# A change to a kernel

A Trainium2 kernel in Tile for eight cores. Each change is traced through the code before it is run; then its result is given, and at the end why.

## The inputs

The reference program's inputs, by name, type and shape, before any split over the cores:

~~~text
x: bfloat16 [128, 128, 256]
adj: bfloat16 [128, 128, 128]
L0_gnn_w_se: bfloat16 [3, 256]
L0_gnn_b_se: bfloat16 [3]
L0_gnn_conv1_w: bfloat16 [256, 256, 1]
L0_gnn_bn1_g: bfloat16 [256]
L0_gnn_bn1_b: bfloat16 [256]
L0_gnn_bn1_m: bfloat16 [256]
L0_gnn_bn1_v: bfloat16 [256]
L0_gnn_conv2_w: bfloat16 [256, 256, 17]
L0_gnn_bn2_g: bfloat16 [256]
L0_gnn_bn2_b: bfloat16 [256]
L0_gnn_bn2_m: bfloat16 [256]
L0_gnn_bn2_v: bfloat16 [256]
L0_gnn_w_msg: bfloat16 [256, 256]
L0_gnn_b_msg: bfloat16 [256]
L0_gnn_w_ih: bfloat16 [768, 512]
L0_gnn_b_ih: bfloat16 [768]
L0_gnn_w_hh: bfloat16 [768, 256]
L0_gnn_b_hh: bfloat16 [768]
L1_gnn_W1: bfloat16 [5, 256, 512]
L1_gnn_b1: bfloat16 [5, 512]
L1_gnn_W2: bfloat16 [5, 512, 256]
L1_gnn_b2: bfloat16 [5, 256]
L1_gnn_fusion_w: bfloat16 [5]
~~~

## The kernel

This version passes the check below.

~~~python
import numpy as np
import ml_dtypes
import concourse.bass as bass
import concourse.tile as tile
from concourse import mybir
BF = mybir.dt.bfloat16
F32 = mybir.dt.float32
ALU = mybir.AluOpType
ACT = mybir.ActivationFunctionType
AX = mybir.AxisListType
RG = [list(range(8))]
EPS = 1e-5
GROUPS = [list(range(25)), list(range(9)), [0, 9, 10, 11, 12, 13, 14],
          [6, 7, 8, 12, 13, 14], [3, 4, 5, 9, 10, 11]]
GN = [25, 9, 7, 6, 6]
GOFF = [0, 100, 136, 164, 188, 212]
NC_ = 212
def input_shard_spec():
    ax = ("core_a", "core_b", "hbm")
    return {"x": (ax, None, None), "adj": (ax, None, None)}
def _tables():
    t = {}
    t["ident"] = np.eye(128)
    sel = np.zeros((128, NC_))
    for g, idx in enumerate(GROUPS):
        for j in range(4):
            for i, n in enumerate(idx):
                sel[32 * j + n, GOFF[g] + j * GN[g] + i] = 1
    t["sel"] = sel
    pm = np.zeros((128, 5, 32))
    for g, idx in enumerate(GROUPS):
        for j in range(4):
            for n in idx:
                pm[32 * j + n, g, idx] = 1
    t["pmask"] = pm.reshape(128, 160)
    t["eye32"] = np.tile(np.eye(32), (4, 1))
    bm = np.zeros((128, 4))
    for j in range(4):
        bm[32 * j:32 * j + 32, j] = 1
    t["bmask"] = bm
    g1 = np.zeros((128, 112))
    gid = np.array([g for g in range(1, 5) for _ in range(4 * GN[g])])
    g1[:112] = (gid[:, None] == gid[None, :])
    for g in range(1, 5):
        g1[111 + g] = gid == g
    t["g1"] = g1
    ind = np.zeros((128, 5))
    ind[np.arange(112), gid] = 1
    t["ind"] = ind
    sc0 = np.zeros((128, 128))
    sc0[:100] = sel[:, :100].T
    sc1 = np.zeros((128, 128))
    sc1[:112] = sel[:, 100:].T
    t["scat0"] = sc0
    t["scat1"] = sc1
    t["ones"] = np.ones((128, 128))
    off, o = {}, 0
    for k, v in t.items():
        off[k] = (o, v.shape[1])
        o += v.shape[1]
    return np.concatenate(list(t.values()), 1).astype(ml_dtypes.bfloat16), off
def kernel(tc, ins, outs):
    nc = tc.nc
    x, adj, out = ins["x"], ins["adj"], outs[0]
    MM, TR = nc.tensor.matmul, nc.tensor.transpose
    tab_np, toff = _tables()
    tab_d = nc.inline_tensor(tab_np, name="consttab")
    import contextlib
    st = contextlib.ExitStack()
    with st:
        P = st.enter_context(tc.sbuf_pool(name="persist", bufs=1))
        pp = st.enter_context(tc.psum_pool(name="pp", bufs=6))
        tp = st.enter_context(tc.psum_pool(name="tp", bufs=2))
        tab = P.tile([128, tab_np.shape[1]], BF, name="tab")
        nc.scalar.dma_start(out=tab[:, 0:128], in_=tab_d[:, 0:128])
        def T(k):
            o, w = toff[k]
            return tab[:, o:o + w]
        ident = T("ident")
        xt = P.tile([128, 4, 4, 256], BF, name="xt")
        xr = x.rearrange("(g j) n d -> j n g d", j=4)
        for c in range(4):
            for j in range(4):
                nc.sync.dma_start(out=xt[32 * j:32 * j + 32, c, :, :], in_=xr[j, 32 * c:32 * c + 32])
        vec = P.tile([64, 128], BF, name="vec")
        nc.vector.memset(vec[:], 0.0)
        vro = {}
        r = 0
        for nm, pat in (("L0_gnn_bn1_g", 2), ("L0_gnn_bn1_b", 2), ("L0_gnn_bn1_m", 2), ("L0_gnn_bn1_v", 2),
                        ("L0_gnn_bn2_g", 2), ("L0_gnn_bn2_b", 2), ("L0_gnn_bn2_m", 2), ("L0_gnn_bn2_v", 2),
                        ("L0_gnn_b_ih", 6), ("L0_gnn_b_hh", 6)):
            nc.gpsimd.dma_start(out=vec[r:r + pat, :], in_=ins[nm].rearrange("(a p) -> a p", p=128))
            vro[nm] = r
            r += pat
        nc.gpsimd.dma_start(out=vec[r:r + 6, :], in_=ins["L0_gnn_w_se"].rearrange("s (k p) -> (s k) p", p=128))
        vro["w_se"] = r
        r += 6
        nc.gpsimd.dma_start(out=vec[r:r + 20, :], in_=ins["L1_gnn_b1"].rearrange("g (m p) -> (g m) p", p=128))
        vro["b1"] = r
        r += 20
        msgb = P.tile([1, 2, 256], BF, name="msgb")
        for i in range(2):
            nc.gpsimd.dma_start(out=msgb[:, i, :], in_=ins["L0_gnn_b_msg"].rearrange("(o d) -> o d", o=1))
        bse = P.tile([128, 3], BF, name="bse")
        nc.gpsimd.dma_start(out=bse[:], in_=ins["L0_gnn_b_se"].rearrange("(o d) -> o d", o=1).broadcast_to([128, 3]))
        fw = P.tile([128, 5], BF, name="fw")
        nc.gpsimd.dma_start(out=fw[:], in_=ins["L1_gnn_fusion_w"].rearrange("(o d) -> o d", o=1).broadcast_to([128, 5]))
        nc.scalar.dma_start(out=tab[:, 128:], in_=tab_d[:, 128:])
        nat_cm = tc.sbuf_pool(name="nat", bufs=1)
        N = nat_cm.__enter__()
        wmsg_n = N.tile([128, 2, 256], BF, name="wmsg_n")
        nc.scalar.dma_start(out=wmsg_n[:], in_=ins["L0_gnn_w_msg"].rearrange("(a p) i -> p a i", p=128))
        c1_n = N.tile([128, 2, 256], BF, name="c1_n")
        nc.scalar.dma_start(out=c1_n[:], in_=ins["L0_gnn_conv1_w"].rearrange("(a p) i k -> p a (i k)", p=128))
        c2_n = N.tile([128, 2, 256, 17], BF, name="c2_n")
        for a in range(2):
            nc.scalar.dma_start(out=c2_n[:, a], in_=ins["L0_gnn_conv2_w"][128 * a:128 * a + 128])
        adj_n = N.tile([128, 16, 128], BF, name="adj_n")
        nc.sync.dma_start(out=adj_n[:], in_=adj.rearrange("b n m -> n b m"))
        whh_n = N.tile([128, 6, 256], BF, name="whh_n")
        nc.sync.dma_start(out=whh_n[:], in_=ins["L0_gnn_w_hh"].rearrange("(a p) i -> p a i", p=128))
        wih_n = N.tile([128, 6, 512], BF, name="wih_n")
        nc.sync.dma_start(out=wih_n[:], in_=ins["L0_gnn_w_ih"].rearrange("(a p) i -> p a i", p=128))
        adjP = P.tile([128, 4, 32], BF, name="adjP")
        ar = adj.rearrange("(g j) n m -> j n g m", j=4)
        for j in range(4):
            nc.gpsimd.dma_start(out=adjP[32 * j:32 * j + 32], in_=ar[j, 0:32, :, 0:32])
        w1 = P.tile([128, 5, 2, 512], BF, name="w1")
        nc.sync.dma_start(out=w1[:], in_=ins["L1_gnn_W1"].rearrange("g (k p) e -> p g k e", p=128))
        w2 = P.tile([128, 5, 4, 256], BF, name="w2")
        nc.sync.dma_start(out=w2[:], in_=ins["L1_gnn_W2"].rearrange("g (k p) e -> p g k e", p=128))
        mhalf = P.tile([128, 20], F32, name="mhalf")
        nc.gpsimd.memset(mhalf[:], -0.5)
        def rsqrt_eps(dst, var, n, shape_tmp):
            t = P.tile([128, n], F32, name=shape_tmp)
            nc.gpsimd.tensor_scalar(out=t[:], in0=var, scalar1=EPS, scalar2=None, op0=ALU.add)
            nc.gpsimd.tensor_tensor(out=dst, in0=t[:], in1=mhalf[:, 0:n], op=ALU.pow)
        hT = P.tile([128, 2, 16, 128], BF, name="hT")
        st6 = P.tile([128, 16, 6], F32, name="st6")
        mv = P.tile([128, 16, 2], F32, name="mv")
        rstd = P.tile([128, 16], F32, name="rstd")
        xn = N.tile([128, 4, 4, 256], BF, name="xn")
        for c in range(4):
            for g in range(4):
                nc.vector.bn_stats(out=st6[:, 4 * c + g, :], in_=xt[:, c, g, :])
            for g in range(4):
                nc.vector.bn_aggr(out=mv[:, 4 * c + g, :], in_=st6[:, 4 * c + g, :])
            rsqrt_eps(rstd[:, 4 * c:4 * c + 4], mv[:, 4 * c:4 * c + 4, 1], 4, f"rt{c}")
            for g in range(4):
                i = 4 * c + g
                nc.vector.tensor_scalar(out=xn[:, c, g, :], in0=xt[:, c, g, :], scalar1=mv[:, i, 0:1],
                                        scalar2=rstd[:, i:i + 1], op0=ALU.subtract, op1=ALU.mult)
            ps = tp.tile([128, 2, 4, 128], BF, name="tps", tag="tp")
            for k in range(2):
                for g in range(4):
                    TR(ps[:, k, g, :], xn[:, c, g, 128 * k:128 * k + 128], ident)
            nc.scalar.activation(out=hT[:, :, :, 32 * c:32 * c + 32],
                                 in_=ps[:].rearrange("p k g (j n) -> p k (g j) n", n=32), func=ACT.Relu)
        ps = tp.tile([128, 64], BF, name="vps", tag="tp")
        TR(ps[:], vec[:], ident[0:64, 0:64])
        vT = P.tile([128, 64], F32, name="vT")
        nc.vector.tensor_copy(vT[:], ps[:])
        wse = P.tile([128, 3, 2], BF, name="wse")
        nc.vector.tensor_copy(wse[:], vT[:, vro["w_se"]:vro["w_se"] + 6].rearrange("p (s k) -> p s k", k=2))
        bnv = P.tile([128, 4], F32, name="bnv")
        bni = P.tile([128, 4], F32, name="bni")
        for i, nm in enumerate(("L0_gnn_bn1_v", "L0_gnn_bn2_v")):
            nc.vector.tensor_copy(bnv[:, 2 * i:2 * i + 2], vT[:, vro[nm]:vro[nm] + 2])
        rsqrt_eps(bni[:], bnv[:], 4, "bnt")
        bsc = P.tile([128, 4], F32, name="bsc")
        bbi = P.tile([128, 4], F32, name="bbi")
        for i, q in enumerate(("L0_gnn_bn1_", "L0_gnn_bn2_")):
            s = slice(2 * i, 2 * i + 2)
            vv = lambda nm: vT[:, vro[q + nm]:vro[q + nm] + 2]
            nc.vector.tensor_mul(bsc[:, s], bni[:, s], vv("g"))
            nc.vector.tensor_mul(bbi[:, s], bsc[:, s], vv("m"))
            nc.vector.tensor_sub(bbi[:, s], vv("b"), bbi[:, s])
        brz = P.tile([128, 4], F32, name="brz")
        nc.vector.tensor_add(brz[:], vT[:, vro["L0_gnn_b_ih"]:vro["L0_gnn_b_ih"] + 4],
                             vT[:, vro["L0_gnn_b_hh"]:vro["L0_gnn_b_hh"] + 4])
        bin_ = vT[:, vro["L0_gnn_b_ih"] + 4:vro["L0_gnn_b_ih"] + 6]
        bhn = vT[:, vro["L0_gnn_b_hh"] + 4:vro["L0_gnn_b_hh"] + 6]
        b1T = vT[:, vro["b1"]:vro["b1"] + 20]
        flip = [0]
        def evac(dst, src):
            flip[0] ^= 1
            if flip[0]:
                nc.vector.tensor_copy(dst, src)
            else:
                nc.scalar.copy(dst, src)
        def wtrans(nat, na, nk, name):
            w = P.tile([128, nk, na * 128], BF, name=name)
            per = 8 // na if na <= 4 else 1
            for k0 in range(0, nk, per):
                kk = min(per, nk - k0)
                ps = tp.tile([128, kk, na * 128], BF, name="wps", tag="tp")
                for k in range(kk):
                    for a in range(na):
                        TR(ps[:, k, 128 * a:128 * a + 128], nat[:, a, 128 * (k0 + k):128 * (k0 + k) + 128], ident)
                evac(w[:, k0:k0 + kk, :], ps[:])
            return w
        c1T = wtrans(c1_n, 2, 2, "c1T")
        wmT = wtrans(wmsg_n, 2, 2, "wmT")
        c1p = P.tile([128, 2, 16, 144], BF, name="c1p")
        nc.gpsimd.memset(c1p[:, :, :, 0:8], 0.0)
        nc.gpsimd.memset(c1p[:, :, :, 136:144], 0.0)
        for m in range(2):
            for q in range(4):
                ps = pp.tile([128, 4, 128], F32, name="c1ps", tag="pp")
                for k in range(2):
                    MM(ps[:], c1T[:, k, 128 * m:128 * m + 128], hT[:, k, 4 * q:4 * q + 4, :], start=k == 0, stop=k == 1)
                nc.scalar.activation(out=c1p[:, m, 4 * q:4 * q + 4, 8:136], in_=ps[:], func=ACT.Relu,
                                     bias=bbi[:, m:m + 1], scale=bsc[:, m:m + 1])
        msg = P.tile([128, 16, 256], BF, name="msg")
        sps = tp.tile([128, 16, 3], F32, name="sps", tag="tp")
        ones = T("ones")
        for q in range(8):
            ps = pp.tile([128, 2, 256], F32, name="mps", tag="pp")
            MM(ps[:], ones[0:1, :], msgb[:], start=True, stop=False)
            for i in range(2):
                b = 2 * q + i
                for k in range(2):
                    MM(ps[:, i, :], hT[:, k, b, :], wmT[:, k, :], start=False, stop=(i == 1 and k == 1))
            nc.scalar.activation(out=msg[:, 2 * q:2 * q + 2, :], in_=ps[:], func=ACT.Relu)
        for b in range(16):
            for k in range(2):
                MM(sps[:, b, :], hT[:, k, b, :], wse[:, :, k], start=k == 0, stop=k == 1)
        sf = P.tile([128, 16, 3], F32, name="sf")
        nc.vector.tensor_tensor(out=sf[:], in0=sps[:], in1=bse[:].unsqueeze(1).broadcast_to([128, 16, 3]), op=ALU.add)
        AL = N.tile([128, 16, 32], BF, name="AL")
        AR = N.tile([128, 16, 32], BF, name="AR")
        nc.gpsimd.memset(AL[:], 0.0)
        nc.gpsimd.memset(AR[:], 0.0)
        nc.gpsimd.memset(AL[:, :, 5:7], -1.0)
        nc.gpsimd.memset(AR[:, :, 3:5], 1.0)
        nc.vector.tensor_copy(AR[:, :, 0:3], sf[:])
        nc.vector.tensor_scalar_mul(AL[:, :, 0:3], AR[:, :, 0:3], 2.0)
        s2 = P.tile([128, 16, 3], F32, name="s2")
        nc.vector.tensor_mul(s2[:], AR[:, :, 0:3], AR[:, :, 0:3])
        sq = P.tile([128, 16], F32, name="sq")
        nc.vector.reduce_sum(out=sq[:], in_=s2[:], axis=AX.X)
        sqh = AR[:, :, 5]
        nc.vector.tensor_copy(sqh, sq[:])
        sql = P.tile([128, 16], F32, name="sql")
        nc.vector.tensor_sub(sql[:], sq[:], sqh)
        nc.vector.tensor_copy(AR[:, :, 6], sql[:])
        nc.vector.tensor_scalar_mul(AL[:, :, 3:5], AR[:, :, 5:7], -1.0)
        ALT = N.tile([128, 4, 128], BF, name="ALT")
        ART = N.tile([128, 4, 128], BF, name="ART")
        ps = tp.tile([128, 2, 4, 128], BF, name="aps", tag="tp")
        for s, src in enumerate((AL, AR)):
            for g in range(4):
                TR(ps[:, s, g, :], src[:, 4 * g:4 * g + 4, :], ident)
        nc.vector.tensor_copy(ALT[:], ps[:, 0])
        nc.vector.tensor_copy(ART[:], ps[:, 1])
        E = N.tile([128, 4, 4, 128], BF, name="E")
        for j in range(4):
            ps = pp.tile([128, 4, 128], F32, name="eps", tag="pp")
            sl = slice(32 * j, 32 * j + 32)
            for g in range(4):
                MM(ps[:, g, :], ALT[sl, g, :], ART[sl, g, :], start=True, stop=True, tile_position=(32 * j, 0))
            nc.scalar.activation(out=E[:, :, j, :], in_=ps[:], func=ACT.Exp)
        At = P.tile([128, 16, 128], BF, name="At")
        for hf in range(2):
            ps = tp.tile([128, 8, 128], BF, name="adps", tag="tp")
            for b in range(8):
                TR(ps[:, b, :], adj_n[:, 8 * hf + b, :], ident)
            nc.vector.tensor_mul(At[:, 8 * hf:8 * hf + 8, :],
                                 E[:, 2 * hf:2 * hf + 2].rearrange("p g j n -> p (g j) n"), ps[:])
        nmpT = P.tile([128, 2, 16, 128], BF, name="nmpT")
        for k in range(2):
            for q in range(4):
                ps = pp.tile([128, 4, 128], F32, name="nps", tag="pp")
                for i in range(4):
                    b = 4 * q + i
                    MM(ps[:, i, :], msg[:, b, 128 * k:128 * k + 128], At[:, b, :], start=True, stop=True)
                evac(nmpT[:, k, 4 * q:4 * q + 4, :], ps[:])
        c2T = P.tile([128, 2, 17, 256], BF, name="c2T")
        for k in range(2):
            for t0 in range(0, 17, 4):
                tn = min(4, 17 - t0)
                ps = tp.tile([128, tn, 256], BF, name="c2ps", tag="tp")
                for t in range(tn):
                    for a in range(2):
                        TR(ps[:, t, 128 * a:128 * a + 128], c2_n[:, a, 128 * k:128 * k + 128, t0 + t], ident)
                evac(c2T[:, k, t0:t0 + tn, :], ps[:])
        wihT = wtrans(wih_n, 6, 4, "wihT")
        whhT = wtrans(whh_n, 6, 2, "whhT")
        adjE = N.tile([128, 4, 32], BF, name="adjE")
        nc.vector.tensor_tensor(out=adjE[:], in0=adjP[:], in1=T("eye32").unsqueeze(1).broadcast_to([128, 4, 32]), op=ALU.add)
        t5 = N.tile([128, 5, 4, 32], BF, name="t5")
        nc.vector.tensor_tensor(out=t5[:], in0=adjE[:].unsqueeze(1).broadcast_to([128, 5, 4, 32]),
                                in1=T("pmask").rearrange("p (a m) -> p a m", m=32).unsqueeze(2).broadcast_to([128, 5, 4, 32]),
                                op=ALU.mult)
        deg = N.tile([128, 20], F32, name="deg")
        nc.vector.reduce_sum(out=deg[:], in_=t5[:].rearrange("p a g m -> p (a g) m"), axis=AX.X)
        dz = N.tile([128, 20], F32, name="dz")
        nc.vector.tensor_scalar(out=dz[:], in0=deg[:], scalar1=0.0, scalar2=None, op0=ALU.is_equal)
        nc.vector.tensor_add(deg[:], deg[:], dz[:])
        dinv = N.tile([128, 20], F32, name="dinv")
        nc.gpsimd.tensor_tensor(out=dinv[:], in0=deg[:], in1=mhalf[:], op=ALU.pow)
        nc.vector.tensor_scalar(out=dz[:], in0=dz[:], scalar1=-1.0, scalar2=1.0, op0=ALU.mult, op1=ALU.add)
        nc.vector.tensor_mul(dinv[:], dinv[:], dz[:])
        Bn = N.tile([128, 20, 32], BF, name="Bn")
        nc.vector.tensor_tensor(out=Bn[:], in0=t5[:].rearrange("p a g m -> p (a g) m"),
                                in1=dinv[:].unsqueeze(2).broadcast_to([128, 20, 32]), op=ALU.mult)
        BD = N.tile([128, 20, 4, 32], BF, name="BD")
        for j in range(4):
            nc.vector.tensor_scalar(out=BD[:, :, j, :], in0=Bn[:], scalar1=T("bmask")[:, j:j + 1], scalar2=None, op0=ALU.mult)
        P1 = P.tile([128, 4, NC_], BF, name="P1")
        P2a = P.tile([128, 4, 100], BF, name="P2a")
        P2b = P.tile([128, 4, 112], BF, name="P2b")
        o_ones, o_g1 = toff["ones"][0], toff["g1"][0]
        for g in range(4):
            nc.sync.dma_start(out=P2a[100:101, g, :], in_=tab_d[0:1, o_ones:o_ones + 100])
            nc.sync.dma_start(out=P2b[112:116, g, :], in_=tab_d[112:116, o_g1:o_g1 + 112])
        sel = T("sel")
        dv3 = dinv[:].rearrange("p (a g) -> p a g", g=4)
        for hf in range(2):
            ps = pp.tile([128, 2, 256], F32, name="p1ps", tag="pp")
            for i in range(2):
                for a in range(5):
                    MM(ps[:, i, GOFF[a]:GOFF[a + 1]], BD[:, 4 * a + 2 * hf + i, :, :], sel[:, GOFF[a]:GOFF[a + 1]],
                       start=True, stop=True)
            for a in range(5):
                w_ = GOFF[a + 1] - GOFF[a]
                nc.vector.tensor_tensor(out=P1[:, 2 * hf:2 * hf + 2, GOFF[a]:GOFF[a + 1]], in0=ps[:, :, GOFF[a]:GOFF[a + 1]],
                                        in1=dv3[:, a, 2 * hf:2 * hf + 2].unsqueeze(2).broadcast_to([128, 2, w_]), op=ALU.mult)
        ps = pp.tile([128, 4, 128], F32, name="p2ps", tag="pp")
        for g in range(4):
            MM(ps[0:100, g, 0:100], sel[:, 0:100], P1[:, g, 0:100], start=True, stop=True)
        nc.vector.tensor_copy(P2a[0:100], ps[0:100, :, 0:100])
        ps = pp.tile([128, 4, 128], F32, name="p3ps", tag="pp")
        for g in range(4):
            MM(ps[0:112, g, 0:112], sel[:, 100:212], P1[:, g, 100:212], start=True, stop=True)
        nc.vector.tensor_tensor(out=P2b[0:112], in0=ps[0:112, :, 0:112],
                                in1=T("g1")[0:112].unsqueeze(1).broadcast_to([112, 4, 112]), op=ALU.mult)
        fmx = P.tile([128, 1], F32, name="fmx")
        nc.vector.reduce_max(out=fmx[:], in_=fw[:], axis=AX.X)
        nfm = P.tile([128, 1], F32, name="nfm")
        nc.vector.tensor_scalar_mul(nfm[:], fmx[:], -1.0)
        fe = P.tile([128, 5], F32, name="fe")
        nc.scalar.activation(out=fe[:], in_=fw[:], func=ACT.Exp, bias=nfm[:, 0:1])
        fs = P.tile([128, 1], F32, name="fs")
        nc.vector.reduce_sum(out=fs[:], in_=fe[:], axis=AX.X)
        fr = P.tile([128, 1], F32, name="fr")
        nc.vector.reciprocal(fr[:], fs[:])
        nc.vector.tensor_scalar(out=fe[:], in0=fe[:], scalar1=fr[:, 0:1], scalar2=None, op0=ALU.mult)
        fi = P.tile([128, 5], F32, name="fi")
        nc.vector.tensor_mul(fi[:], fe[:], T("ind"))
        nw1 = P.tile([128, 1], F32, name="nw1")
        nc.vector.reduce_sum(out=nw1[:], in_=fi[:], axis=AX.X)
        nw0 = fe[:, 0:1]
        nat_cm.__exit__(None, None, None)
        xcT = P.tile([128, 2, 16, 128], BF, name="xcT")
        W = st.enter_context(tc.sbuf_pool(name="work", bufs=2, reuse_waits="tile"))
        for m in range(2):
            pss = [pp.tile([128, 4, 128], F32, name=f"cps{q}", tag="pp") for q in range(4)]
            for k in range(2):
                for t in range(17):
                    for q in range(4):
                        MM(pss[q][:], c2T[:, k, t, 128 * m:128 * m + 128], c1p[:, k, 4 * q:4 * q + 4, t:t + 128],
                           start=(k == 0 and t == 0), stop=(k == 1 and t == 16))
            for q in range(4):
                tmp = W.tile([128, 4, 128], F32, name="ctmp")
                nc.vector.scalar_tensor_tensor(out=tmp[:], in0=pss[q][:], scalar=bsc[:, 2 + m:3 + m],
                                               in1=hT[:, m, 4 * q:4 * q + 4, :], op0=ALU.mult, op1=ALU.add)
                nc.scalar.activation(out=xcT[:, m, 4 * q:4 * q + 4, :], in_=tmp[:], func=ACT.Relu,
                                     bias=bbi[:, 2 + m:3 + m])
        R = st.enter_context(tc.sbuf_pool(name="recv", bufs=2, reuse_waits="tile"))
        def gather_out(fin, c):
            every = R.tile([128, 8, 4, 256], BF, name="every")
            with tc.collective(replica_groups=RG, shared_outs=[every[:]], sems=1) as cc:
                (recv,) = cc.sems
                cc.remote_dma_broadcast_einops(every[:], fin[:], remote_sem=recv, repeat="R p g d -> S p R g d")
                cc.wait_inc(recv, 16, acquire=[every[:]])
            orr = out.rearrange("(r g j) n d -> j n r g d", j=4, g=4)
            for j in range(4):
                eng = nc.sync if j % 2 else nc.scalar
                eng.dma_start(out=orr[j, 32 * c:32 * c + 32].rearrange("n r g d -> n (r g) d"),
                              in_=every[32 * j:32 * j + 32].rearrange("n r g d -> n (r g) d"))
        x1f = P.tile([128, 4, 256], F32, name="x1f")
        def gru(c):
            ns = slice(32 * c, 32 * c + 32)
            oT = W.tile([128, 2, 16, 32], BF, name="oT")
            rhs = [xcT[:, 0, :, ns], xcT[:, 1, :, ns], nmpT[:, 0, :, ns], nmpT[:, 1, :, ns]]
            hh = [hT[:, 0, :, ns], hT[:, 1, :, ns]]
            for m in range(2):
                def gate(off, ih, wh):
                    ps = pp.tile([128, 16, 32], F32, name="gps", tag="pp")
                    o = off + 128 * m
                    ops = []
                    if wh:
                        ops += [(whhT[:, k, o:o + 128], hh[k]) for k in range(2)]
                    if ih:
                        ops += [(wihT[:, k, o:o + 128], rhs[k]) for k in range(4)]
                    for i, (l, r_) in enumerate(ops):
                        MM(ps[:], l, r_, start=i == 0, stop=i == len(ops) - 1)
                    return ps
                pr = gate(0, True, True)
                pn = gate(512, False, True)
                pi = gate(512, True, False)
                pz = gate(256, True, True)
                rr = W.tile([128, 16, 32], BF, name="rr")
                nc.scalar.activation(out=rr[:], in_=pr[:], func=ACT.Sigmoid, bias=brz[:, m:m + 1])
                zz = W.tile([128, 16, 32], BF, name="zz")
                nc.scalar.activation(out=zz[:], in_=pz[:], func=ACT.Sigmoid, bias=brz[:, 2 + m:3 + m])
                t1 = W.tile([128, 16, 32], F32, name="t1")
                nc.vector.scalar_tensor_tensor(out=t1[:], in0=pn[:], scalar=bhn[:, m:m + 1], in1=rr[:],
                                               op0=ALU.add, op1=ALU.mult)
                t2 = W.tile([128, 16, 32], F32, name="t2")
                nc.vector.tensor_add(t2[:], pi[:], t1[:])
                nn = W.tile([128, 16, 32], BF, name="nn")
                nc.scalar.activation(out=nn[:], in_=t2[:], func=ACT.Tanh, bias=bin_[:, m:m + 1])
                dd = W.tile([128, 16, 32], BF, name="dd")
                nc.vector.tensor_sub(dd[:], hh[m], nn[:])
                nc.vector.tensor_mul(dd[:], dd[:], zz[:])
                nc.vector.tensor_add(oT[:, m], dd[:], nn[:])
            fin = x1f if c == 0 else W.tile([128, 4, 256], BF, name="fin")
            ps = tp.tile([128, 4, 256], BF, name="ops", tag="tp")
            for g in range(4):
                for m in range(2):
                    TR(ps[:, g, 128 * m:128 * m + 128], oT[:, m, 4 * g:4 * g + 4, :], ident)
            nc.vector.tensor_add(fin[:], ps[:], xt[:, c])
            if c:
                gather_out(fin, c)
        gru(0)
        def l1():
            s6 = W.tile([128, 4, 6], F32, name="s6")
            m2 = W.tile([128, 4, 2], F32, name="m2")
            rs = W.tile([128, 4], F32, name="rs")
            for g in range(4):
                nc.vector.bn_stats(out=s6[:, g, :], in_=x1f[:, g, :])
                nc.vector.bn_aggr(out=m2[:, g, :], in_=s6[:, g, :])
            rsqrt_eps(rs[:], m2[:, :, 1], 4, "rtl1")
            nm = W.tile([128, 4], F32, name="nm")
            nc.vector.scalar_tensor_tensor(out=nm[:], in0=m2[:, :, 0], scalar=-1.0, in1=rs[:], op0=ALU.mult, op1=ALU.mult)
            h2 = P.tile([128, 4, 256], BF, name="h2")
            for g in range(4):
                nc.scalar.activation(out=h2[:, g, :], in_=x1f[:, g, :], func=ACT.Relu, bias=nm[:, g:g + 1],
                                     scale=rs[:, g:g + 1])
            hm = P.tile([128, 2, 4, NC_], BF, name="hm")
            for k in range(2):
                for hf in range(2):
                    ps = pp.tile([128, 2, NC_], F32, name="hmps", tag="pp")
                    for i in range(2):
                        g = 2 * hf + i
                        MM(ps[:, i, :], h2[:, g, 128 * k:128 * k + 128], P1[:, g, :], start=True, stop=True)
                    evac(hm[:, k, 2 * hf:2 * hf + 2, :], ps[:])
            H1 = P.tile([128, 4, 4, NC_], BF, name="H1")
            for a in range(5):
                w_ = GOFF[a + 1] - GOFF[a]
                cs = slice(GOFF[a], GOFF[a + 1])
                for em in range(4):
                    ps = pp.tile([128, 4, w_], F32, name="h1ps", tag="pp")
                    for k in range(2):
                        MM(ps[:], w1[:, a, k, 128 * em:128 * em + 128], hm[:, k, :, cs], start=k == 0, stop=k == 1)
                    bb = b1T[:, 4 * a + em:4 * a + em + 1]
                    if em % 2:
                        nc.scalar.activation(out=H1[:, em, :, cs], in_=ps[:], func=ACT.Relu, bias=bb)
                    else:
                        nc.vector.tensor_scalar(out=H1[:, em, :, cs], in0=ps[:], scalar1=bb, scalar2=0.0,
                                                op0=ALU.add, op1=ALU.max)
            S2T = P.tile([128, 2, 4, NC_], BF, name="S2T")
            for a in range(5):
                w_ = GOFF[a + 1] - GOFF[a]
                cs = slice(GOFF[a], GOFF[a + 1])
                for k in range(2):
                    ps = pp.tile([128, 4, w_], F32, name="s2ps", tag="pp")
                    for em in range(4):
                        MM(ps[:], w2[:, a, em, 128 * k:128 * k + 128], H1[:, em, :, cs], start=em == 0, stop=em == 3)
                    evac(S2T[:, k, :, cs], ps[:])
            b2d = ins["L1_gnn_b2"]
            fin = P.tile([128, 4, 256], BF, name="fin0")
            for g in range(4):
                sa = P.tile([128, 256], BF, name=f"sa{g}")
                sb = P.tile([128, 256], BF, name=f"sb{g}")
                nc.gpsimd.dma_start(out=sa[100:101, :], in_=b2d[0:1, :])
                nc.gpsimd.dma_start(out=sb[112:116, :], in_=b2d[1:5, :])
                ps = tp.tile([128, 2, 256], BF, name="stps", tag="tp")
                for k in range(2):
                    TR(ps[0:100, 0, 128 * k:128 * k + 128], S2T[:, k, g, 0:100], ident)
                    TR(ps[0:112, 1, 128 * k:128 * k + 128], S2T[:, k, g, 100:212], ident)
                evac(sa[0:100, :], ps[0:100, 0])
                evac(sb[0:112, :], ps[0:112, 1])
                p2 = pp.tile([128, 2, 256], F32, name="m2ps", tag="pp")
                MM(p2[0:100, 0, :], P2a[0:101, g, :], sa[0:101, :], start=True, stop=True)
                MM(p2[0:112, 1, :], P2b[0:116, g, :], sb[0:116, :], start=True, stop=True)
                ra = W.tile([128, 256], BF, name="ra")
                rb = W.tile([128, 256], BF, name="rb")
                nc.scalar.activation(out=ra[0:100], in_=p2[0:100, 0, :], func=ACT.Relu, scale=nw0[0:100])
                nc.scalar.activation(out=rb[0:112], in_=p2[0:112, 1, :], func=ACT.Relu, scale=nw1[0:112])
                p3 = pp.tile([128, 256], F32, name="scps", tag="pp")
                MM(p3[:], T("scat0")[0:100, :], ra[0:100], start=True, stop=False)
                MM(p3[:], T("scat1")[0:112, :], rb[0:112], start=False, stop=True)
                nc.vector.tensor_add(fin[:, g, :], p3[:], x1f[:, g, :])
            gather_out(fin, 0)
        l1()
        for c in range(1, 4):
            gru(c)
~~~

## The check

Each version is built for the chip and then run in the instruction-level simulator with its race detector on. The run must end, and the outputs must be finite and agree with the reference within bounds. A version can fail by a data race, a semaphore race, a deadlock, NaN or inf, wrong values, a read of memory that it has not written, or a refusal by the build. The simulator fills memory that was never written with NaN and refuses most reads of bytes that still belong to an earlier tile. Tile gives a tile its slot at its first write; tiles of one tag take their slots in the order in which the code first writes them, while other ready work may be reordered; a deadlock over slots is found when the kernel is built.

## Change 1, to the kernel above

~~~diff
--- before.py
+++ after.py
@@ -3,6 +3,7 @@
 import concourse.bass as bass
 import concourse.tile as tile
 from concourse import mybir
+from concourse.replica_groups import get_cc_xor_peer_info
 BF = mybir.dt.bfloat16
 F32 = mybir.dt.float32
 ALU = mybir.AluOpType
@@ -69,19 +70,27 @@
     st = contextlib.ExitStack()
     with st:
         P = st.enter_context(tc.sbuf_pool(name="persist", bufs=1))
+        C_cm = tc.sbuf_pool(name="conv", bufs=1)
         pp = st.enter_context(tc.psum_pool(name="pp", bufs=6))
         tp = st.enter_context(tc.psum_pool(name="tp", bufs=2))
         tab = P.tile([128, tab_np.shape[1]], BF, name="tab")
-        nc.scalar.dma_start(out=tab[:, 0:128], in_=tab_d[:, 0:128])
+        nc.sync.dma_start(out=tab[:, 0:128], in_=tab_d[:, 0:128])
         def T(k):
             o, w = toff[k]
             return tab[:, o:o + w]
         ident = T("ident")
+        C = C_cm.__enter__()
+        nat_cm = tc.sbuf_pool(name="nat", bufs=1)
+        N = nat_cm.__enter__()
+        c1_n = N.tile([128, 2, 256], BF, name="c1_n")
+        nc.scalar.dma_start(out=c1_n[:], in_=ins["L0_gnn_conv1_w"].rearrange("(a p) i k -> p a (i k)", p=128))
         xt = P.tile([128, 4, 4, 256], BF, name="xt")
-        xr = x.rearrange("(g j) n d -> j n g d", j=4)
-        for c in range(4):
+        xr = x.rearrange("(j g) (c n) d -> j n (g c) d", g=4, n=32)
+        for gh in range(2):
             for j in range(4):
-                nc.sync.dma_start(out=xt[32 * j:32 * j + 32, c, :, :], in_=xr[j, 32 * c:32 * c + 32])
+                eng = nc.sync if j % 2 == 0 else nc.scalar
+                eng.dma_start(out=xt[32 * j:32 * j + 32, 2 * gh:2 * gh + 2].rearrange("p g c d -> p (g c) d"),
+                              in_=xr[j, :, 8 * gh:8 * gh + 8])
         vec = P.tile([64, 128], BF, name="vec")
         nc.vector.memset(vec[:], 0.0)
         vro = {}
@@ -98,37 +107,43 @@
         nc.gpsimd.dma_start(out=vec[r:r + 20, :], in_=ins["L1_gnn_b1"].rearrange("g (m p) -> (g m) p", p=128))
         vro["b1"] = r
         r += 20
-        msgb = P.tile([1, 2, 256], BF, name="msgb")
-        for i in range(2):
-            nc.gpsimd.dma_start(out=msgb[:, i, :], in_=ins["L0_gnn_b_msg"].rearrange("(o d) -> o d", o=1))
-        bse = P.tile([128, 3], BF, name="bse")
-        nc.gpsimd.dma_start(out=bse[:], in_=ins["L0_gnn_b_se"].rearrange("(o d) -> o d", o=1).broadcast_to([128, 3]))
-        fw = P.tile([128, 5], BF, name="fw")
-        nc.gpsimd.dma_start(out=fw[:], in_=ins["L1_gnn_fusion_w"].rearrange("(o d) -> o d", o=1).broadcast_to([128, 5]))
-        nc.scalar.dma_start(out=tab[:, 128:], in_=tab_d[:, 128:])
-        nat_cm = tc.sbuf_pool(name="nat", bufs=1)
-        N = nat_cm.__enter__()
         wmsg_n = N.tile([128, 2, 256], BF, name="wmsg_n")
-        nc.scalar.dma_start(out=wmsg_n[:], in_=ins["L0_gnn_w_msg"].rearrange("(a p) i -> p a i", p=128))
-        c1_n = N.tile([128, 2, 256], BF, name="c1_n")
-        nc.scalar.dma_start(out=c1_n[:], in_=ins["L0_gnn_conv1_w"].rearrange("(a p) i k -> p a (i k)", p=128))
+        nc.sync.dma_start(out=wmsg_n[:], in_=ins["L0_gnn_w_msg"].rearrange("(a p) i -> p a i", p=128))
         c2_n = N.tile([128, 2, 256, 17], BF, name="c2_n")
         for a in range(2):
-            nc.scalar.dma_start(out=c2_n[:, a], in_=ins["L0_gnn_conv2_w"][128 * a:128 * a + 128])
-        adj_n = N.tile([128, 16, 128], BF, name="adj_n")
-        nc.sync.dma_start(out=adj_n[:], in_=adj.rearrange("b n m -> n b m"))
+            nc.sync.dma_start(out=c2_n[:, a], in_=ins["L0_gnn_conv2_w"][128 * a:128 * a + 128])
+        msgb = P.tile([1, 2, 256], BF, name="msgb")
+        nc.sync.dma_start(out=msgb[:], in_=ins["L0_gnn_b_msg"].rearrange("(o i d) -> o i d", o=1, i=1).broadcast_to([1, 2, 256]))
+        nc.sync.dma_start(out=tab[:, 128:], in_=tab_d[:, 128:])
+        bse = P.tile([128, 3], BF, name="bse")
+        nc.sync.dma_start(out=bse[:], in_=ins["L0_gnn_b_se"].rearrange("(o d) -> o d", o=1).broadcast_to([128, 3]))
+        adj_n = N.tile([128, 8, 2, 128], BF, name="adj_n")
+        nc.sync.dma_start(out=adj_n[:], in_=adj.rearrange("b n m -> (b n m)").rearrange("(q p r m) -> p q r m", p=128, r=2, m=128))
         whh_n = N.tile([128, 6, 256], BF, name="whh_n")
         nc.sync.dma_start(out=whh_n[:], in_=ins["L0_gnn_w_hh"].rearrange("(a p) i -> p a i", p=128))
         wih_n = N.tile([128, 6, 512], BF, name="wih_n")
         nc.sync.dma_start(out=wih_n[:], in_=ins["L0_gnn_w_ih"].rearrange("(a p) i -> p a i", p=128))
         adjP = P.tile([128, 4, 32], BF, name="adjP")
-        ar = adj.rearrange("(g j) n m -> j n g m", j=4)
+        ar = adj.rearrange("(j g) n m -> j n g m", g=4)
         for j in range(4):
-            nc.gpsimd.dma_start(out=adjP[32 * j:32 * j + 32], in_=ar[j, 0:32, :, 0:32])
+            nc.sync.dma_start(out=adjP[32 * j:32 * j + 32], in_=ar[j, 0:32, :, 0:32])
         w1 = P.tile([128, 5, 2, 512], BF, name="w1")
         nc.sync.dma_start(out=w1[:], in_=ins["L1_gnn_W1"].rearrange("g (k p) e -> p g k e", p=128))
         w2 = P.tile([128, 5, 4, 256], BF, name="w2")
         nc.sync.dma_start(out=w2[:], in_=ins["L1_gnn_W2"].rearrange("g (k p) e -> p g k e", p=128))
+        fw = P.tile([128, 5], BF, name="fw")
+        nc.sync.dma_start(out=fw[:], in_=ins["L1_gnn_fusion_w"].rearrange("(o d) -> o d", o=1).broadcast_to([128, 5]))
+        P1 = P.tile([128, 4, NC_], BF, name="P1")
+        P2a = P.tile([128, 4, 100], BF, name="P2a")
+        P2b = P.tile([128, 4, 112], BF, name="P2b")
+        SA = P.tile([128, 4, 256], BF, name="SA")
+        SB = P.tile([128, 4, 256], BF, name="SB")
+        o_ones, o_g1 = toff["ones"][0], toff["g1"][0]
+        b2d = ins["L1_gnn_b2"]
+        nc.sync.dma_start(out=P2a[100:101], in_=tab_d[0:1, o_ones:o_ones + 100].unsqueeze(1).broadcast_to([1, 4, 100]))
+        nc.sync.dma_start(out=P2b[112:116], in_=tab_d[112:116, o_g1:o_g1 + 112].unsqueeze(1).broadcast_to([4, 4, 112]))
+        nc.sync.dma_start(out=SA[100:101], in_=b2d[0:1, :].unsqueeze(1).broadcast_to([1, 4, 256]))
+        nc.sync.dma_start(out=SB[112:116], in_=b2d[1:5, :].unsqueeze(1).broadcast_to([4, 4, 256]))
         mhalf = P.tile([128, 20], F32, name="mhalf")
         nc.gpsimd.memset(mhalf[:], -0.5)
         def rsqrt_eps(dst, var, n, shape_tmp):
@@ -140,22 +155,23 @@
         mv = P.tile([128, 16, 2], F32, name="mv")
         rstd = P.tile([128, 16], F32, name="rstd")
         xn = N.tile([128, 4, 4, 256], BF, name="xn")
-        for c in range(4):
-            for g in range(4):
-                nc.vector.bn_stats(out=st6[:, 4 * c + g, :], in_=xt[:, c, g, :])
-            for g in range(4):
-                nc.vector.bn_aggr(out=mv[:, 4 * c + g, :], in_=st6[:, 4 * c + g, :])
-            rsqrt_eps(rstd[:, 4 * c:4 * c + 4], mv[:, 4 * c:4 * c + 4, 1], 4, f"rt{c}")
-            for g in range(4):
-                i = 4 * c + g
-                nc.vector.tensor_scalar(out=xn[:, c, g, :], in0=xt[:, c, g, :], scalar1=mv[:, i, 0:1],
+        hTv = hT[:].rearrange("p k (j g) (c n) -> p k g j c n", g=4, n=32)
+        for g in range(4):
+            for c in range(4):
+                nc.vector.bn_stats(out=st6[:, 4 * g + c, :], in_=xt[:, g, c, :])
+            for c in range(4):
+                nc.vector.bn_aggr(out=mv[:, 4 * g + c, :], in_=st6[:, 4 * g + c, :])
+            rsqrt_eps(rstd[:, 4 * g:4 * g + 4], mv[:, 4 * g:4 * g + 4, 1], 4, f"rt{g}")
+            for c in range(4):
+                i = 4 * g + c
+                nc.vector.tensor_scalar(out=xn[:, g, c, :], in0=xt[:, g, c, :], scalar1=mv[:, i, 0:1],
                                         scalar2=rstd[:, i:i + 1], op0=ALU.subtract, op1=ALU.mult)
             ps = tp.tile([128, 2, 4, 128], BF, name="tps", tag="tp")
             for k in range(2):
-                for g in range(4):
-                    TR(ps[:, k, g, :], xn[:, c, g, 128 * k:128 * k + 128], ident)
-            nc.scalar.activation(out=hT[:, :, :, 32 * c:32 * c + 32],
-                                 in_=ps[:].rearrange("p k g (j n) -> p k (g j) n", n=32), func=ACT.Relu)
+                for c in range(4):
+                    TR(ps[:, k, c, :], xn[:, g, c, 128 * k:128 * k + 128], ident)
+            for k in range(2):
+                nc.scalar.activation(out=hTv[:, k, g], in_=ps[:, k].rearrange("p c (j n) -> p j c n", n=32), func=ACT.Relu)
         ps = tp.tile([128, 64], BF, name="vps", tag="tp")
         TR(ps[:], vec[:], ident[0:64, 0:64])
         vT = P.tile([128, 64], F32, name="vT")
@@ -201,17 +217,18 @@
             return w
         c1T = wtrans(c1_n, 2, 2, "c1T")
         wmT = wtrans(wmsg_n, 2, 2, "wmT")
-        c1p = P.tile([128, 2, 16, 144], BF, name="c1p")
-        nc.gpsimd.memset(c1p[:, :, :, 0:8], 0.0)
-        nc.gpsimd.memset(c1p[:, :, :, 136:144], 0.0)
+        c1p = C.tile([128, 2, 16, 4, 36], BF, name="c1p")
+        nc.gpsimd.memset(c1p[:, :, :, :, 0:2], 0.0)
+        nc.gpsimd.memset(c1p[:, :, :, :, 34:36], 0.0)
         for m in range(2):
             for q in range(4):
                 ps = pp.tile([128, 4, 128], F32, name="c1ps", tag="pp")
                 for k in range(2):
                     MM(ps[:], c1T[:, k, 128 * m:128 * m + 128], hT[:, k, 4 * q:4 * q + 4, :], start=k == 0, stop=k == 1)
-                nc.scalar.activation(out=c1p[:, m, 4 * q:4 * q + 4, 8:136], in_=ps[:], func=ACT.Relu,
+                nc.scalar.activation(out=c1p[:, m, 4 * q:4 * q + 4, :, 2:34].rearrange("p b f s -> p b s f"),
+                                     in_=ps[:].rearrange("p b (s f) -> p b s f", f=4), func=ACT.Relu,
                                      bias=bbi[:, m:m + 1], scale=bsc[:, m:m + 1])
-        msg = P.tile([128, 16, 256], BF, name="msg")
+        msg = C.tile([128, 16, 256], BF, name="msg")
         sps = tp.tile([128, 16, 3], F32, name="sps", tag="tp")
         ones = T("ones")
         for q in range(8):
@@ -260,13 +277,17 @@
             for g in range(4):
                 MM(ps[:, g, :], ALT[sl, g, :], ART[sl, g, :], start=True, stop=True, tile_position=(32 * j, 0))
             nc.scalar.activation(out=E[:, :, j, :], in_=ps[:], func=ACT.Exp)
-        At = P.tile([128, 16, 128], BF, name="At")
+        At = C.tile([128, 16, 128], BF, name="At")
         for hf in range(2):
-            ps = tp.tile([128, 8, 128], BF, name="adps", tag="tp")
-            for b in range(8):
-                TR(ps[:, b, :], adj_n[:, 8 * hf + b, :], ident)
-            nc.vector.tensor_mul(At[:, 8 * hf:8 * hf + 8, :],
-                                 E[:, 2 * hf:2 * hf + 2].rearrange("p g j n -> p (g j) n"), ps[:])
+            ps = tp.tile([128, 4, 2, 128], BF, name="adps", tag="tp")
+            for q in range(4):
+                for r in range(2):
+                    TR(ps[:, q, r, :], adj_n[:, 4 * hf + q, r, :], ident)
+            for r in range(2):
+                nc.vector.tensor_mul(
+                    At[:, 8 * hf:8 * hf + 8, :].rearrange("p b (n r) -> p r b n", r=2)[:, r],
+                    E[:, 2 * hf:2 * hf + 2].rearrange("p g j (n r) -> p r (g j) n", r=2)[:, r],
+                    ps[:, :, r, :].rearrange("p q (b n) -> p q b n", b=2))
         nmpT = P.tile([128, 2, 16, 128], BF, name="nmpT")
         for k in range(2):
             for q in range(4):
@@ -275,7 +296,7 @@
                     b = 4 * q + i
                     MM(ps[:, i, :], msg[:, b, 128 * k:128 * k + 128], At[:, b, :], start=True, stop=True)
                 evac(nmpT[:, k, 4 * q:4 * q + 4, :], ps[:])
-        c2T = P.tile([128, 2, 17, 256], BF, name="c2T")
+        c2T = C.tile([128, 2, 17, 256], BF, name="c2T")
         for k in range(2):
             for t0 in range(0, 17, 4):
                 tn = min(4, 17 - t0)
@@ -307,13 +328,6 @@
         BD = N.tile([128, 20, 4, 32], BF, name="BD")
         for j in range(4):
             nc.vector.tensor_scalar(out=BD[:, :, j, :], in0=Bn[:], scalar1=T("bmask")[:, j:j + 1], scalar2=None, op0=ALU.mult)
-        P1 = P.tile([128, 4, NC_], BF, name="P1")
-        P2a = P.tile([128, 4, 100], BF, name="P2a")
-        P2b = P.tile([128, 4, 112], BF, name="P2b")
-        o_ones, o_g1 = toff["ones"][0], toff["g1"][0]
-        for g in range(4):
-            nc.sync.dma_start(out=P2a[100:101, g, :], in_=tab_d[0:1, o_ones:o_ones + 100])
-            nc.sync.dma_start(out=P2b[112:116, g, :], in_=tab_d[112:116, o_g1:o_g1 + 112])
         sel = T("sel")
         dv3 = dinv[:].rearrange("p (a g) -> p a g", g=4)
         for hf in range(2):
@@ -353,36 +367,120 @@
         nw0 = fe[:, 0:1]
         nat_cm.__exit__(None, None, None)
         xcT = P.tile([128, 2, 16, 128], BF, name="xcT")
+        C2_cm = tc.sbuf_pool(name="conv2", bufs=1, reuse_waits="tile")
+        C2 = C2_cm.__enter__()
+        CW_cm = tc.sbuf_pool(name="cwork", bufs=2, reuse_waits="tile")
+        CW = CW_cm.__enter__()
+        X = [c1p[:, :, :, f, :] for f in range(4)]
+        SH = [128, 2, 16, 36]
+        F = {}
+        lo, hi = slice(0, 35), slice(1, 36)
+        def sub(nm, a, b, w, eng):
+            t = C2.tile(SH, BF, name=nm)
+            eng.tensor_tensor(out=t[:, :, :, 0:w], in0=a, in1=b, op=ALU.subtract)
+            return t
+        wt = c2T[:, :, 0:16, :].rearrange("p k (a t) o -> p t k a o", t=4)
+        def wadd(nm, a, b, eng):
+            t = C2.tile([128, 2, 4, 256], BF, name=nm)
+            eng.tensor_tensor(out=t[:], in0=a, in1=b, op=ALU.add)
+            return t
+        V, G = nc.vector, nc.gpsimd
+        Wt = {(1, 1): wt[:, 0], (1, 3): wt[:, 1], (3, 1): wt[:, 2], (3, 3): wt[:, 3]}
+        w21 = wadd("w21", wt[:, 0], wt[:, 2], V)
+        w23 = wadd("w23", wt[:, 1], wt[:, 3], V)
+        Wt[2, 1], Wt[2, 3] = w21[:], w23[:]
+        Wt[2, 2] = wadd("w22", w21[:], w23[:], V)[:]
+        Wt[1, 2] = wadd("w12", wt[:, 0], wt[:, 1], G)[:]
+        Wt[3, 2] = wadd("w32", wt[:, 2], wt[:, 3], G)[:]
+        F[2, 2] = X[3]
+        F[1, 2] = sub("F12", X[1][..., lo], X[3][..., lo], 35, V)[:]
+        F[3, 2] = sub("F32", X[1][..., hi], X[3][..., lo], 35, V)[:]
+        E10 = sub("E10", X[0], X[1], 36, G)[:]
+        E11 = sub("E11", X[2], X[3], 36, V)[:]
+        F[2, 1] = E11
+        F[1, 1] = sub("F11", E10[..., lo], E11[..., lo], 35, V)[:]
+        F[3, 1] = sub("F31", E10[..., hi], E11[..., lo], 35, V)[:]
+        E30 = sub("E30", X[2], X[1], 36, G)[:]
+        E31 = sub("E31", X[0][..., hi], X[3][..., lo], 35, V)[:]
+        F[2, 3] = E31
+        F[1, 3] = sub("F13", E30[..., lo], E31[..., lo], 35, V)[:]
+        F[3, 3] = sub("F33", E30[..., hi], E31[..., lo], 35, V)[:]
+        def prod(j1, j0, m):
+            ps = pp.tile([128, 16, 32], F32, name="cps", tag="pp")
+            ops = [(Wt[j1, j0][:, k, a, 128 * m:128 * m + 128], F[j1, j0][:, k, :, a:a + 32])
+                   for k in range(2) for a in range(4)]
+            if j1 != 2 and j0 != 2:
+                q = (j1 - 1) + (j0 - 1) // 2
+                ops += [(c2T[:, k, 16, 128 * m:128 * m + 128], c1p[:, k, :, q, 4:36]) for k in range(2)]
+            for i, (l, r_) in enumerate(ops):
+                MM(ps[:], l, r_, start=i == 0, stop=i == len(ops) - 1)
+            return ps
+        def wtile(nm):
+            return CW.tile([128, 16, 32], F32, name=nm)
+        hph = hT[:].rearrange("p k b (s f) -> p f k b s", f=4)
+        xph = xcT[:].rearrange("p k b (s f) -> p f k b s", f=4)
+        a22, v20, v21 = {}, {}, {}
+        for m in range(2):
+            ps = prod(2, 2, m)
+            a22[m] = wtile(f"a22")
+            nc.scalar.copy(a22[m][:], ps[:])
+        for m in range(2):
+            ps = prod(1, 2, m)
+            v20[m] = wtile("v20")
+            V.tensor_add(v20[m][:], ps[:], a22[m][:])
+        for m in range(2):
+            ps = prod(3, 2, m)
+            v21[m] = wtile("v21")
+            V.tensor_add(v21[m][:], ps[:], a22[m][:])
+        for j0 in (1, 3):
+            q0 = (j0 - 1) // 2
+            us = {}
+            for m in range(2):
+                ps = prod(2, j0, m)
+                for q1, v in ((0, v20), (1, v21)):
+                    t = wtile(f"tt{q1}")
+                    V.tensor_add(t[:], ps[:], v[m][:])
+                    G.tensor_scalar(out=t[:], in0=t[:], scalar1=bsc[:, 2 + m:3 + m], scalar2=0.0, op0=ALU.mult, op1=ALU.add)
+                    G.tensor_tensor(out=t[:], in0=t[:], in1=hph[:, 2 * q1 + q0, m], op=ALU.add)
+                    us[q1, m] = t
+            for j1 in (1, 3):
+                q1 = (j1 - 1) // 2
+                for m in range(2):
+                    ps = prod(j1, j0, m)
+                    y = wtile("yy")
+                    V.scalar_tensor_tensor(out=y[:], in0=ps[:], scalar=bsc[:, 2 + m:3 + m], in1=us[q1, m][:],
+                                           op0=ALU.mult, op1=ALU.add)
+                    nc.scalar.activation(out=xph[:, 2 * q1 + q0, m], in_=y[:], func=ACT.Relu, bias=bbi[:, 2 + m:3 + m])
+        CW_cm.__exit__(None, None, None)
+        C2_cm.__exit__(None, None, None)
+        C_cm.__exit__(None, None, None)
         W = st.enter_context(tc.sbuf_pool(name="work", bufs=2, reuse_waits="tile"))
-        for m in range(2):
-            pss = [pp.tile([128, 4, 128], F32, name=f"cps{q}", tag="pp") for q in range(4)]
-            for k in range(2):
-                for t in range(17):
-                    for q in range(4):
-                        MM(pss[q][:], c2T[:, k, t, 128 * m:128 * m + 128], c1p[:, k, 4 * q:4 * q + 4, t:t + 128],
-                           start=(k == 0 and t == 0), stop=(k == 1 and t == 16))
-            for q in range(4):
-                tmp = W.tile([128, 4, 128], F32, name="ctmp")
-                nc.vector.scalar_tensor_tensor(out=tmp[:], in0=pss[q][:], scalar=bsc[:, 2 + m:3 + m],
-                                               in1=hT[:, m, 4 * q:4 * q + 4, :], op0=ALU.mult, op1=ALU.add)
-                nc.scalar.activation(out=xcT[:, m, 4 * q:4 * q + 4, :], in_=tmp[:], func=ACT.Relu,
-                                     bias=bbi[:, 2 + m:3 + m])
-        R = st.enter_context(tc.sbuf_pool(name="recv", bufs=2, reuse_waits="tile"))
+        D = st.enter_context(tc.tile_pool(name="obuf", bufs=1, space=bass.MemoryType.DRAM))
+        obs = [D.tile([128, 32, 256], BF, name=f"ob{c}") for c in range(4)]
+        cc = st.enter_context(tc.collective(replica_groups=RG, shared_outs=[o[:] for o in obs], sems=4))
         def gather_out(fin, c):
-            every = R.tile([128, 8, 4, 256], BF, name="every")
-            with tc.collective(replica_groups=RG, shared_outs=[every[:]], sems=1) as cc:
-                (recv,) = cc.sems
-                cc.remote_dma_broadcast_einops(every[:], fin[:], remote_sem=recv, repeat="R p g d -> S p R g d")
-                cc.wait_inc(recv, 16, acquire=[every[:]])
-            orr = out.rearrange("(r g j) n d -> j n r g d", j=4, g=4)
-            for j in range(4):
-                eng = nc.sync if j % 2 else nc.scalar
-                eng.dma_start(out=orr[j, 32 * c:32 * c + 32].rearrange("n r g d -> n (r g) d"),
-                              in_=every[32 * j:32 * j + 32].rearrange("n r g d -> n (r g) d"))
+            ob = obs[c]
+            ns = slice(32 * c, 32 * c + 32)
+            own = out[0:16].rearrange("(j g) n d -> j n g d", g=4)
+            for arm in tc.SwitchCoreId([mybir.EngineType.Pool, mybir.EngineType.SP], n=128):
+                r = arm.logical % 8
+                if r:
+                    peer = get_cc_xor_peer_info(arm.logical, r, node_id_4=arm.node_id_4)
+                    cc.remote_dma(ob[16 * r:16 * r + 16].rearrange("(j g) n d -> j n g d", g=4), fin[:],
+                                  remote_sem=cc.sems[c], pid=peer.peer_pid, routing_id=peer.peer_routing_id,
+                                  dma_engine_mask=peer.peer_dma_mask)
+                else:
+                    n = sum(get_cc_xor_peer_info(arm.logical + q, q, node_id_4=arm.node_id_4).peer_dma_mask.bit_count()
+                            for q in range(1, 8))
+                    cc.wait_entry_barrier(synchronizes=[ob[:]])
+                    cc.wait_inc(cc.sems[c], n, acquire=[ob[:]])
+                    for j in range(4):
+                        nc.sync.dma_start(out=own[j, ns], in_=fin[32 * j:32 * j + 32])
+                    nc.sync.dma_start(out=out[16:, ns].rearrange("b n d -> b (n d)"), in_=ob[16:].rearrange("b n d -> b (n d)"))
         x1f = P.tile([128, 4, 256], F32, name="x1f")
         def gru(c):
             ns = slice(32 * c, 32 * c + 32)
-            oT = W.tile([128, 2, 16, 32], BF, name="oT")
+            oT = W.tile([128, 2, 4, 4, 32], BF, name="oT")
             rhs = [xcT[:, 0, :, ns], xcT[:, 1, :, ns], nmpT[:, 0, :, ns], nmpT[:, 1, :, ns]]
             hh = [hT[:, 0, :, ns], hT[:, 1, :, ns]]
             for m in range(2):
@@ -415,13 +513,14 @@
                 dd = W.tile([128, 16, 32], BF, name="dd")
                 nc.vector.tensor_sub(dd[:], hh[m], nn[:])
                 nc.vector.tensor_mul(dd[:], dd[:], zz[:])
-                nc.vector.tensor_add(oT[:, m], dd[:], nn[:])
+                jg = lambda t: t[:].rearrange("p (j g) n -> p j g n", g=4)
+                nc.vector.tensor_add(oT[:, m].rearrange("p g j n -> p j g n"), jg(dd), jg(nn))
             fin = x1f if c == 0 else W.tile([128, 4, 256], BF, name="fin")
             ps = tp.tile([128, 4, 256], BF, name="ops", tag="tp")
             for g in range(4):
                 for m in range(2):
-                    TR(ps[:, g, 128 * m:128 * m + 128], oT[:, m, 4 * g:4 * g + 4, :], ident)
-            nc.vector.tensor_add(fin[:], ps[:], xt[:, c])
+                    TR(ps[:, g, 128 * m:128 * m + 128], oT[:, m, g], ident)
+            nc.vector.tensor_add(fin[:], ps[:], xt[:, :, c])
             if c:
                 gather_out(fin, c)
         gru(0)
@@ -470,22 +569,17 @@
                     for em in range(4):
                         MM(ps[:], w2[:, a, em, 128 * k:128 * k + 128], H1[:, em, :, cs], start=em == 0, stop=em == 3)
                     evac(S2T[:, k, :, cs], ps[:])
-            b2d = ins["L1_gnn_b2"]
             fin = P.tile([128, 4, 256], BF, name="fin0")
             for g in range(4):
-                sa = P.tile([128, 256], BF, name=f"sa{g}")
-                sb = P.tile([128, 256], BF, name=f"sb{g}")
-                nc.gpsimd.dma_start(out=sa[100:101, :], in_=b2d[0:1, :])
-                nc.gpsimd.dma_start(out=sb[112:116, :], in_=b2d[1:5, :])
                 ps = tp.tile([128, 2, 256], BF, name="stps", tag="tp")
                 for k in range(2):
                     TR(ps[0:100, 0, 128 * k:128 * k + 128], S2T[:, k, g, 0:100], ident)
                     TR(ps[0:112, 1, 128 * k:128 * k + 128], S2T[:, k, g, 100:212], ident)
-                evac(sa[0:100, :], ps[0:100, 0])
-                evac(sb[0:112, :], ps[0:112, 1])
+                evac(SA[0:100, g, :], ps[0:100, 0])
+                evac(SB[0:112, g, :], ps[0:112, 1])
                 p2 = pp.tile([128, 2, 256], F32, name="m2ps", tag="pp")
-                MM(p2[0:100, 0, :], P2a[0:101, g, :], sa[0:101, :], start=True, stop=True)
-                MM(p2[0:112, 1, :], P2b[0:116, g, :], sb[0:116, :], start=True, stop=True)
+                MM(p2[0:100, 0, :], P2a[0:101, g, :], SA[0:101, g, :], start=True, stop=True)
+                MM(p2[0:112, 1, :], P2b[0:116, g, :], SB[0:116, g, :], start=True, stop=True)
                 ra = W.tile([128, 256], BF, name="ra")
                 rb = W.tile([128, 256], BF, name="rb")
                 nc.scalar.activation(out=ra[0:100], in_=p2[0:100, 0, :], func=ACT.Relu, scale=nw0[0:100])
~~~

### Trace

1. The diff's hunks, in order.
 - Imports, pools: `get_cc_xor_peer_info`; pool `conv` (C), entered before `nat`. Loads move among the gpsimd, scalar and sync queues.
 - `xt` becomes [32j+n, g, c, d] with batch b=4j+g.
 - `adj_n` becomes [p, q, r, m]. `msgb`, `P2a`, `P2b`, `SA`, `SB` get broadcast DMAs.
 - LayerNorm loops swap g and c; `hTv` view.
 - `c1p` becomes four phases of 36; `msg`, `At`, `c2T` move to C; the `At` products are split by r.
 - Conv2 becomes nine products with pools `conv2` and `cwork`.
 - `gather_out`: four DRAM tiles `ob{c}`, one collective, four semaphores, arms by core.
 - `oT` order changes; `sa`/`sb` become `SA`/`SB`.

2. Does the `xt` load match its readers? `xr = x.rearrange("(j g) (c n) d -> j n (g c) d", ...)`: for gh=0 columns 0..7 are g=0,1 with c=0..3, into `xt[32j.., 0:2]`; gh=1 gives g=2,3. All 16 (g,c) pairs are written. The transpose gives `ps[:, k, c, 32j+n]`; the output `hTv[:, k, g]` is [p, j, c, n], and the input is rearranged to the same. Batch 4j+g, node 32c+n: correct for all 16 batches.

3. `adjP` uses "(j g)", and `BD[:, 4a+g]` pairs block j with g, the layout of `x1f`. In `gru`, `jg(dd)` splits 16 into (j g), and `oT[:, m].rearrange("p g j n -> p j g n")` stores each under g. `TR(..., oT[:, m, g])` yields partitions 32j+n. `xt[:, :, c]` is [128,4,256], the shape of `fin`. These agree.

4. `adj_n`: flat row = 256q+2p+r, so b=2q+p//64 and n=2(p%64)+r. After the transpose `ps[m, q, r, p]`, for hf=1 q=3: batch 8+7=15, the last row. Output `[p, b, n]` for parity r is [128,8,64], in0 is [128,8,64], and in1 is `"p q (b n) -> p q b n"` = [128,4,2,64]. Iteration order is the same and each has 512 elements. Only one input is in PSUM, and three free dims suffice. Does the builder demand equal ranks? The printed lines do not say; this stays a small risk.

5. `c1p`: data at s=2..33, zeros at 0:2 and 34:36, so every byte 0..35 is written. Padded position 4(s+2)+f equals node+8 as before. The activation output "p b f s -> p b s f" meets `"p b (s f)"` in shape [128,4,32,4].

6. Is the conv2 algebra right? Tap t=4a+2·t1+t0, output phase 2·q1+q0. One two-phase level uses W0(X0−X1), (W0+W1)X1, W1(X0 shifted−X1); outputs are first+second and third+second.
 Low-bit level: differences E1=(X0−X1, X2−X3), middle (X1,X3), E3=(X2−X1, X0[hi]−X3[lo]). These are `E10`,`E11`,`X[1]/X[3]`,`E30`,`E31`.
 High-bit level: `F11`=E10−E11, `F31`=E10[hi]−E11[lo], `F12`=X1−X3, `F32`=X1[hi]−X3[lo], `F13`, `F33` likewise.
 Weights: w21=wt0+wt2, w23=wt1+wt3, w12=wt0+wt1, w32=wt2+wt3, w22=all. They match.

7. Output sum: y = p(j1,j0)+p(2,j0)+p(j1,2)+p(2,2). `v20`/`v21` hold the last two, `tt` adds p(2,j0), then ·bsc + hT, then `y` adds bsc·p. Tap 16 reads phase q, `4:36`, added once, in the products with both indices odd. Correct. BF16 rounding of differences and weight sums adds some error; magnitudes are modest and later stages already use bf16.

8. Unwritten reads in `F`? Width-35 tiles have column 35 unwritten. Products read `a:a+32`, last a=3: columns 3..34. `E31[..., lo]` reads 0..34; `E10[..., hi]` reads 1..35, written with width 36. Closed by the widths passed to `sub`.

9. Engine rules. `G` operations read only SBUF (`c1p`, `c2T`, `t`, `hph`, `bsc`); GpSimd has no PSUM access, as the Trainium skill states, and all `ps` reads here are by V or ScalarE. `prod` fills [128,16,32] F32 = 2048 B, exactly one bank, and its first matmul starts the group.

10. Slots. `cwork` has two per tag. a22, v20, v21: two each. `tt0`,`tt1`: j0=1 takes m=0,1; j0=3 takes them again after the `y` operations of j0=1, which precede in code. `yy`: eight, each released by its activation. `conv2` names are all distinct. No cycle.

11. Space per partition. Persist, 32 B padded: tab 2080, xt 8192, w1+w2 20480, P1/P2 3392, SA+SB 4096, hT 8192, nmpT 8192, wihT+whhT 9216, c1T+wmT 2048, xcT 8192, x1f 4096, h2/hm/H1/S2T/fin0 17664, small ones about 3650: about 99490. C: 9216+8192+4096+17408=38912. conv2: 10·2304+5·4096=43520. cwork: 6·2·2048=24576. Sum about 206500 against about 208 KiB: about 6 KiB spare. With `nat` (about 57400) instead: about 195800. Exits run nat, cwork, conv2, conv, last in first out; W reuses with `reuse_waits="tile"`.

12. Broadcast rows: `P2a[100:101]`, `P2b[112:116]`, `SA[100:101]`, `SB[112:116]` are loaded before `m2ps` reads 0:101 and 0:116; the rest comes from vector instructions and evac. `msgb` [1,2,256] is written whole.

13. `gather_out`. Core r≠0 sends `fin` to its xor peer r, core 0, at `ob[16r:16r+16]`; core 0 waits `cc.wait_inc(cc.sems[c], n, acquire=[ob[:]])`, n the sum of mask bits over seven senders, one increment per participating engine. The original's 16 over eight senders fits two each. Each c has its own semaphore and tile, so no chunk can satisfy another's wait. Core 0 copies 16 own rows and `ob[16:]`, 112 rows; all 128 batches of each of four chunks are covered. Rows 0..15 of `ob` are never read.

14. Remote destination is [4,32,4,256] against `fin` [128,4,256]: same element order, dims not mergeable on the DRAM side. Whether `remote_dma` accepts it is not printed. Source `fin` in W has two slots for c=1..3; the third write waits for chunk 1's sends, which depend on nothing later.

15. Cores 1..7 no longer write `out`. The output's sharding is not printed; only the input spec is. If all copies were compared, this would be NaN. The lines show a deliberate gather to core 0, but do not prove which copy is read.

16. Weighing: layout, algebra, widths, slots and bytes close. The riskiest new access is core 0's read of `ob[16:]`, closed by the full-count `wait_inc` with `acquire=[ob[:]]`. Open points are the unequal ranks in steps 4 and 14 and the unwritten outputs of other cores. None is shown to fail, so a pass is forecast.

Verdict before the run: it passes the check (chance of passing: 66 in 100).

### Result

The version passed the check.

## Why change 1 passed

A near version produced NaN or inf:

~~~text
concourse.bass_interp.WorkerFailure: Worker process crashed during simulation: 3 (exit code 1), 5 (exit code 1)
Worker 3 raised bass_rust.NonfiniteError: ob0_1084 has 917504 nan elements, 100%
(The other workers' errors are in this exception's `raised`, and on stderr.)
~~~

From that version to this one:

~~~diff
--- before.py
+++ after.py
@@ -463,5 +463,5 @@
             ns = slice(32 * c, 32 * c + 32)
             own = out[0:16].rearrange("(j g) n d -> j n g d", g=4)
-            for arm in tc.SwitchCoreId([mybir.EngineType.Pool], n=128):
+            for arm in tc.SwitchCoreId([mybir.EngineType.Pool, mybir.EngineType.SP], n=128):
                 r = arm.logical % 8
                 if r:
@@ -475,7 +475,7 @@
                     cc.wait_entry_barrier(synchronizes=[ob[:]])
                     cc.wait_inc(cc.sems[c], n, acquire=[ob[:]])
-            for j in range(4):
-                (nc.sync if j % 2 else nc.scalar).dma_start(out=own[j, ns], in_=fin[32 * j:32 * j + 32])
-            nc.sync.dma_start(out=out[16:, ns].rearrange("b n d -> b (n d)"), in_=ob[16:].rearrange("b n d -> b (n d)"))
+                    for j in range(4):
+                        nc.sync.dma_start(out=own[j, ns], in_=fin[32 * j:32 * j + 32])
+                    nc.sync.dma_start(out=out[16:, ns].rearrange("b n d -> b (n d)"), in_=ob[16:].rearrange("b n d -> b (n d)"))
         x1f = P.tile([128, 4, 256], F32, name="x1f")
         def gru(c):
~~~

The fragile place is the copy out of `ob[16:]` in `gather_out`. Each core whose `r` is not 0 pushes `fin` into its peer's `ob[16 * r:16 * r + 16]`. Within the group, only the core with `r` equal to 0 receives anything, so only there are rows 16 to 127 ever written.

In this version the reads stand inside `else:`, after `cc.wait_inc(cc.sems[c], n, acquire=[ob[:]])`. That call executes nothing itself, but the later read of `ob` in this arm waits for all seven senders' increments. The switch now lists `mybir.EngineType.SP`, the engine whose queue issues these copies.

The near version had the same sends and the same wait, but the copies followed the switch and so ran on every core. A dependent after the join waits for the largest total, and the join pads the other arms up to it. Padding supplies a count, not data. A sender core therefore read its own `ob0`, which nobody had filled.

The message fits: workers 3 and 5 failed, and `ob[16:]` has 112 · 32 · 256 = 917504 elements, 100% NaN. The message names the tile but no instruction; the copy into `out[16:, ns]` is the only read of `ob` in the code, and it covers exactly that many elements.

On a chip. No chip run of this version is shown, and a pass in the simulator leaves that open.

The trace in hindsight. Step 13 decided the case: seven senders, a separate semaphore per chunk, and 16 own rows plus 112 received rows on core 0. It and step 16 named the right access and credited `wait_inc`. They did not ask whether the sender cores also read their unfilled `ob`; the `else:` arm closes that.

The recounted sums hold: 38912, 43520 and 24576 bytes, and a total near 206500 against about 208 KiB.

The pass settles, for this check, the unequal shapes left open in steps 4 and 14. It also settles step 15: the outputs that the sender cores leave unwritten do not fail the comparison. Those three doubts rested on lines not printed.

To carry over. When an all-core gather becomes a push to one core, check that each read of the receive buffer stands in the arm of the core that receives, since the join's padding supplies a count on the other cores but no data.
